# A change to a kernel

A Trainium2 kernel in raw Bass. Each change is traced through the code before it is run; then its result is given, and at the end why.

## The kernel

This version passes the check below. Lines that stand in the diff are not repeated here, as marked.

~~~python
from contextlib import ExitStack
import concourse.bass as bass
from concourse import mybir
P = 128
Q = 32
F32 = mybir.dt.float32
F32R = mybir.dt.float32r
I32 = mybir.dt.int32
ACT = mybir.ActivationFunctionType
ALU = mybir.AluOpType
PICKED = (2, 3, 17, 18, 19, 21)
def runs(fields):
    out = []
    for at, f in enumerate(fields):
        if out and out[-1][1] + out[-1][2] == f:
            out[-1][2] += 1
# ... lines 17 to 22 stand in the diff
    NF = F + 1
    H1, H2 = w_top1.shape[1], w_top2.shape[1]
    U = 4
    BS = U * P
    BLOCKS = B // BS
    NG = 4
    NCOL = 28
    CH = NCOL // 4
    UG = 8
    UNITS = P // (NG * UG)
    N1, N2 = H1 // P, H2 // P
    turned = [f for f in range(NF) if f not in PICKED]
    TG = 4
    TGROUPS = -(-len(turned) // TG)
    NT = TGROUPS * U // 2
    NP = len(PICKED)
    V = tables[PICKED[0]].shape[0]
# ... lines 40 to 48 stand in the diff
        def sb(name, shape, dt=F32):
            return ctx.enter_context(nc.sbuf_tensor(name, shape, dt))
        def psum(name, shape):
            return ctx.enter_context(nc.psum_tensor(name, shape, F32))
        def sem(name):
            return ctx.enter_context(nc.semaphore(name))
        ident = sb("ident", [P, P])
        ids_sb = sb("ids_sb", [P, B // P, F], I32)
        ids_now = sb("ids_now", [P, U, F], I32)
        rows = sb("rows", [P, U, len(turned), D])
        xt = sb("xt", [P, P, Q])
        looked = sb("looked", [P, 2, NP, BS])
        raw = sb("raw", [VP, 2, VC, D])
        tbl_hi = sb("tbl_hi", [VP, 2, VC, D], F32R)
        tbl_lo = sb("tbl_lo", [VP, 2, VC, D], F32R)
# ... lines 64 to 89 stand in the diff
        gathered = [sem(f"gathered{u}") for u in range(U)]
# ... lines 91 to 114 stand in the diff
            nc.gpsimd.affine_select(out=ident[:, :], in_=ident[:, :], compare_op=ALU.not_equal, fill=1.0,
                                    base=0, pattern=[[-1, P]], channel_multiplier=1).then_inc(ident_ready, 1)
            nc.gpsimd.iota(row_no[:, :], pattern=[[1, VC]], base=0, channel_multiplier=VC,
                           allow_small_or_imprecise_dtypes=True).then_inc(row_no_ready, 1)
            pool.wait_ge(ids_loaded, 16)
            with pool.Fori(0, BLOCKS) as s:
                for u in range(U):
                    pool.wait_ge(slot_free, U * s + u + 1)
                    nc.gpsimd.tensor_copy(ids_now[:, u, :], ids_sb[:, U * s + u, :]).then_inc(ids_copied, 1)
                    pool.wait_ge(ids_copied, U * s + u + 1)
                    pool.sem_inc(tiles_begun, 1)
                    for at, f in enumerate(turned[:-1]):
                        pool.indirect_dma_start(
                            rows[:, u, at, :], None, tables[f],
                            bass.IndirectOffsetOnAxis(ids_now[:, u, f:f + 1], 0)).then_inc(gathered[u], 16)
        @block.sync
        def _(sp):
            def load_lookup(blk, k, first=False):
                b, f = k % 2, PICKED[k]
                if not (first and k < 2):
                    sp.wait_ge(onehot_ready, VC * (NP * blk + k - before(k) + 1))
                src = tables[f].rearrange("(p c) d -> p c d", c=VC)
                most = VP // 16 * 16
                sp.dma_start(raw[0:most, b], src[0:most]).then_inc(raw_loaded[b], 16)
                sp.dma_start(raw[most:VP, b], src[most:VP]).then_inc(raw_loaded[b], 16)
                sp.dma_start(ids_row[:, b, :], ids_t[f:f + 1, bass.ds(blk * BS, BS)].broadcast_to([P, BS]))\
                    .then_inc(raw_loaded[b], 16)
            sp.dma_start(ids_sb[:, :, :], ids.rearrange("(t p) f -> p t f", p=P)).then_inc(ids_loaded, 16)
            for k in range(NP):
                load_lookup(0, k, first=True)
# ... lines 145 to 281 stand in the diff
                act.dma_start(w3[:, k:k + 1], w_top3[k * P:(k + 1) * P, :]).then_inc(wr_loaded, 16)
            for k in range(N1):
# ... lines 284 to 321 stand in the diff
                    pe.wait_ge(gathered[u], 16 * (len(turned) - 1) * (s + 1))
                    for k in range(TGROUPS):
                        m = TGROUPS * u + k
                        pe.wait_ge(t_free[m % 2], NT * s + m // 2 + 1)
                        for i in range(min(TG, len(turned) - TG * k)):
# ... lines 327 to 340 stand in the diff
                                                    xt[:, b:b + NG, 0:NCOL], start=True, stop=True)
# ... lines 342 to 377 stand in the diff
            block_steps(BLOCKS - 1, False)
_TABLES = 26
_INS = (["r_dense_features", "ids"] + [f"tbl_{f}" for f in range(_TABLES)]
        + ["W_top1", "b_top1", "W_top2", "b_top2", "W_top3"])
def kernel(**inputs):
    import numpy as np
    import concourse.bacc as bacc
    from concourse.bass_utils import run_bass_kernel_spmd
    nc = bacc.Bacc("TRN2", target_bir_lowering=False, num_devices=1)
    given = {name: np.ascontiguousarray(inputs[name]) for name in _INS}
    given["ids_t"] = np.ascontiguousarray(given["ids"].T)
    arrays, ap = {}, {}
    for name, a in given.items():
        arrays[f"in_{name}"] = a
        ap[name] = nc.dram_tensor(f"in_{name}", a.shape, mybir.dt.from_np(a.dtype), kind="ExternalInput").ap()
    out = nc.dram_tensor("out_y", (given["ids"].shape[0], 1), F32, kind="ExternalOutput").ap()
    dlrm_tower(nc, ap["r_dense_features"], ap["ids"], ap["ids_t"], [ap[f"tbl_{f}"] for f in range(_TABLES)],
               ap["W_top1"], ap["b_top1"], ap["W_top2"], ap["b_top2"], ap["W_top3"], out)
    r = run_bass_kernel_spmd(nc, [arrays], core_ids=[0])
    return r.results[0]["out_y"]
~~~

## The check

Each version is built for the chip and then run in the instruction-level simulator with its race detector on. The run must end, and the outputs must be finite and agree with the reference within bounds. A version can fail by a data race, a semaphore race, a deadlock, NaN or inf, wrong values, a read of memory that it has not written, or a refusal by the build. The simulator fills memory that was never written with NaN and refuses most reads of bytes that still belong to an earlier tile.

## Change 1, to the kernel above

~~~diff
--- before.py
+++ after.py
@@ -17,6 +17,8 @@
         else:
             out.append([at, f, 1])
     return out
+def part(n, places, i):
+    return range(n * i // places, n * (i + 1) // places)
 def dlrm_tower(nc, dense, ids, ids_t, tables, w_top1, b_top1, w_top2, b_top2, w_top3, out):
     B, D = dense.shape
     F = len(tables)
@@ -40,9 +42,12 @@
     VC = 8
     VP = V // VC
     RING = 4
-    lots = [list(range(-(-NP * u // U), -(-NP * (u + 1) // U))) for u in range(U)]
-    OH = [len(range(i, NP, 2)) for i in range(2)]
-    PER = [OH[0] + 4, OH[1] + 3]
+    LOOKS = NP * VC
+    TILE_LOOKS = LOOKS // 2 // U
+    TILE_PLACES = 2 + UNITS
+    LAYER_LOOKS = LOOKS - U * TILE_LOOKS
+    L1_PLACES = 3
+    LAYER_PLACES = 1 + N1 * L1_PLACES + 1 + N1 + 1
     assert all(tables[f].shape[0] == V for f in PICKED) and V == VC * VP and VP <= P and VC % RING == 0
     assert D == P and F < NCOL <= Q and B == BLOCKS * BS and TGROUPS * U % 2 == 0 and BLOCKS > 1
     with ExitStack() as ctx:
@@ -64,26 +69,35 @@
         ids_row = sb("ids_row", [P, 2, BS], I32)
         onehot = sb("onehot", [VP, RING, BS], F32R)
         row_no = sb("row_no", [P, VC])
-        dense_t = sb("dense_t", [P, BS])
-        feat = sb("feat", [P, CH, BS])
-        w1_pairs = sb("w1_pairs", [P, CH, H1])
-        w1_dense = sb("w1_dense", [P, 2, H1])
-        w1_x = sb("w1_x", [P, H1])
+        feat = sb("feat", [P, CH, P])
+        feat_hi = sb("feat_hi", [P, CH, BS], F32R)
+        feat_lo = sb("feat_lo", [P, CH, BS], F32R)
+        x_hi = sb("x_hi", [P, BS], F32R)
+        x_lo = sb("x_lo", [P, BS], F32R)
+        w1_hi = sb("w1_hi", [P, CH, H1], F32R)
+        w1_lo = sb("w1_lo", [P, CH, H1], F32R)
+        w1x_hi = sb("w1x_hi", [P, H1], F32R)
+        w1x_lo = sb("w1x_lo", [P, H1], F32R)
         w2 = sb("w2", [P, N1, H2])
         w3 = sb("w3", [P, N2])
         b1 = sb("b1", [P, N1])
         b2 = sb("b2", [P, N2])
         h1 = sb("h1", [P, N1, BS])
         h2 = sb("h2", [P, N2, BS])
-        y = sb("y", [1, B])
+        y = sb("y", [1, BS])
+        late = U - 2
+        assert 2 * len(turned) * D >= (CH + 2) * H1
+        w1_raw = rows[:, late:U].rearrange("p u f d -> p (u f d)")[:, 0:(CH + 2) * H1]\
+            .rearrange("p (c n) -> p c n", n=H1)
         ps_t = [psum(f"ps_t{i}", [P, TG * P]) for i in range(2)]
         ps_g = [psum(f"ps_g{i}", [P, UG, P]) for i in range(2)]
-        ps_m = [psum(f"ps_m{i}", [P, BS]) for i in range(2)]
+        ps_m, ps_l = psum("ps_m", [P, BS]), psum("ps_l", [P, BS])
         ident_zero, ident_ready = sem("ident_zero"), sem("ident_ready")
         row_no_ready = sem("row_no_ready")
         pads_ready = sem("pads_ready")
-        w1_zero, w1_loaded, w1_summed = sem("w1_zero"), sem("w1_loaded"), sem("w1_summed")
-        wx_loaded, wr_loaded = sem("wx_loaded"), sem("wr_loaded")
+        w1_zero, w1_loaded, wx_loaded = sem("w1_zero"), sem("w1_loaded"), sem("wx_loaded")
+        wx_summed, w1_hi_ready, w1_lo_ready = sem("wx_summed"), sem("w1_hi_ready"), sem("w1_lo_ready")
+        wr_loaded = sem("wr_loaded")
         ids_loaded, ids_copied = sem("ids_loaded"), sem("ids_copied")
         tiles_begun = sem("tiles_begun")
         dense_loaded = [sem(f"dense_loaded{u}") for u in range(U)]
@@ -91,24 +105,28 @@
         slot_free = sem("slot_free")
         raw_loaded = [sem(f"raw_loaded{i}") for i in range(2)]
         hi_ready, lo_ready = sem("hi_ready"), sem("lo_ready")
-        ids_ready = sem("ids_ready")
         onehot_ready = sem("onehot_ready")
         onehot_begun = sem("onehot_begun")
+        l_ready, l_free = sem("l_ready"), sem("l_free")
+        m_ready, m_free = sem("m_ready"), sem("m_free")
         filled = sem("filled")
         t_ready = [sem(f"t_ready{i}") for i in range(2)]
         t_free = [sem(f"t_free{i}") for i in range(2)]
         g_ready = sem("g_ready")
         g_free = [sem(f"g_free{i}") for i in range(2)]
-        m_ready = [sem(f"m_ready{i}") for i in range(2)]
-        m_free = [sem(f"m_free{i}") for i in range(2)]
+        f_hi_ready, f_lo_ready = sem("f_hi_ready"), sem("f_lo_ready")
         y_stored = sem("y_stored")
         block = ctx.enter_context(nc.Block())
         def pair_row(a, b):
             return D + F + a * (F - 1) - a * (a - 1) // 2 + b - a - 1
-        def m_base(i, s):
-            return PER[i] * s + OH[i]
         def before(k):
             return 2 if k >= 2 else k + NP - max(x for x in range(NP) if x % 2 == k % 2)
+        def turns_done(i, s, u):
+            return NT * s + len(range(i, TGROUPS * (u + 1), 2)) + 1
+        def tile_looks(u, i):
+            return [u * TILE_LOOKS + x for x in part(TILE_LOOKS, TILE_PLACES, i)]
+        def layer_looks(i):
+            return [U * TILE_LOOKS + x for x in part(LAYER_LOOKS, LAYER_PLACES, i)]
         @block.gpsimd
         def _(pool):
             pool.wait_ge(ident_zero, 1)
@@ -145,137 +163,195 @@
             with sp.Fori(0, BLOCKS - 1) as s:
                 for k in range(NP):
                     load_lookup(s + 1, k)
-            sp.wait_ge(y_stored, 16 * BLOCKS)
-        def move_transposed(eng, copy, parity, s, u):
-            for k in range(TGROUPS):
+            sp.wait_ge(y_stored, 16 * (BLOCKS + 1))
+        def move_transposed(eng, copy, parity, s, u, groups):
+            for k in groups:
                 m = TGROUPS * u + k
                 if m % 2 != parity:
                     continue
                 group = turned[TG * k:TG * k + TG]
-                bank = ps_t[parity]
                 eng.wait_ge(t_ready[parity], NT * s + m // 2 + 1)
-                if F in group:
-                    at = group.index(F)
-                    copy(dense_t[:, u * P:(u + 1) * P], bank[:, at * P:(at + 1) * P])
                 for at, f, n in runs(group):
                     last = copy(xt[:, :, f:f + n],
-                                bank[:, at * P:(at + n) * P].rearrange("p (f b) -> p b f", f=n))
+                                ps_t[parity][:, at * P:(at + n) * P].rearrange("p (f b) -> p b f", f=n))
                 last.then_inc(t_free[parity], 1)
-        def move_gram(eng, copy, mine, quads, s, u):
-            for v in range(UNITS):
-                eng.wait_ge(g_ready, UNITS * (U * s + u) + v + 1)
-                for q in quads:
-                    for j in range(4):
-                        src = ps_g[v % 2][Q * q:Q * q + Q, :, q * NCOL:(q + 1) * NCOL]\
-                            .rearrange("p i (c j) -> p j i c", j=4)[:, j]
-                        b = u * P + v * NG * UG + q
-                        dst = feat[Q * j:Q * j + Q, :, b:b + NG * (UG - 1) + 1:NG].rearrange("p c i -> p i c")
-                        last = copy(dst, src)
-                last.then_inc(g_free[mine], 1)
-        def move_looked(eng, copy, i, blk, base, ks):
-            for k in ks:
-                if k % 2 == i:
-                    eng.wait_ge(m_ready[i], base + k // 2 + 1)
-                    copy(looked[:, blk % 2, k, :], ps_m[i][:, :]).then_inc(m_free[i], 1)
+        def move_gram(eng, copy, mine, quads, s, u, v):
+            eng.wait_ge(g_ready, UNITS * (U * s + u) + v + 1)
+            for q in quads:
+                for j in range(4):
+                    src = ps_g[v % 2][Q * q:Q * q + Q, :, q * NCOL:(q + 1) * NCOL]\
+                        .rearrange("p i (c j) -> p j i c", j=4)[:, j]
+                    b = v * NG * UG + q
+                    dst = feat[Q * j:Q * j + Q, :, b:b + NG * (UG - 1) + 1:NG].rearrange("p c i -> p i c")
+                    last = copy(dst, src)
+            last.then_inc(g_free[mine], 1)
         @block.vector
         def _(dve):
-            def make_onehots(blk, base, ks):
-                for k in ks:
-                    r, b = NP * blk + k, k % 2
-                    dve.wait_ge(hi_ready, r + 1)
-                    nc.vector.tensor_tensor(tbl_lo[:, b], raw[:, b], tbl_hi[:, b].bitcast(F32), ALU.subtract)\
-                        .then_inc(lo_ready, 1)
-                    dve.wait_ge(ids_ready, r + 1)
-                    for c in range(VC):
-                        dve.wait_ge(onehot_begun, VC * r + c + 1)
-                        nc.vector.tensor_scalar(onehot[:, c % RING, :], ps_t[b][0:VP, :], row_no[0:VP, c:c + 1],
-                                                None, ALU.is_equal).then_inc(onehot_ready, 1)
-                move_looked(dve, nc.vector.tensor_copy, 1, blk, base, ks)
+            def move_looked(blk, k):
+                dve.wait_ge(l_ready, NP * blk + k + 1)
+                nc.vector.tensor_copy(looked[:, blk % 2, k, :], ps_l[:, :]).then_inc(l_free, 1)
+            def make_onehots(blk, chunks):
+                for x in chunks:
+                    k, c = divmod(x, VC)
+                    b = k % 2
+                    if c == 0:
+                        dve.wait_ge(hi_ready, NP * blk + k + 1)
+                        nc.vector.tensor_tensor(tbl_lo[:, b], raw[:, b], tbl_hi[:, b].bitcast(F32),
+                                                ALU.subtract).then_inc(lo_ready, 1)
+                    dve.wait_ge(onehot_begun, LOOKS * blk + x + 1)
+                    nc.vector.tensor_tensor(onehot[:, c % RING, :], ids_row[0:VP, b, :],
+                                            row_no[0:VP, c:c + 1].broadcast_to([VP, BS]),
+                                            ALU.is_equal).then_inc(onehot_ready, 1)
+                    if c == 0 and k > 0:
+                        move_looked(blk, k - 1)
             def block_steps(s, look):
                 for u in range(U):
-                    move_transposed(dve, nc.vector.tensor_copy, 0, s, u)
+                    half = TGROUPS // 2
                     if look:
-                        make_onehots(s + 1, m_base(1, s), lots[u])
-                    move_gram(dve, nc.vector.tensor_copy, 0, (0, 1), s, u)
-                at = m_base(1, s) + (OH[1] if look else 0)
-                for k, (dst, bias) in enumerate([(h1[:, 1], b1[:, 1:2]), (h1[:, 3], b1[:, 3:4]),
-                                                 (h2[:, 1], b2[:, 1:2])]):
-                    dve.wait_ge(m_ready[1], at + k + 1)
-                    nc.vector.tensor_scalar(dst, ps_m[1][:, :], bias, 0.0, ALU.add, ALU.max)\
-                        .then_inc(m_free[1], 1)
+                        make_onehots(s + 1, tile_looks(u, 0))
+                    move_transposed(dve, nc.vector.tensor_copy, 0, s, u, range(half))
+                    if look:
+                        make_onehots(s + 1, tile_looks(u, 1))
+                    move_transposed(dve, nc.vector.tensor_copy, 0, s, u, range(half, TGROUPS))
+                    dve.wait_ge(t_free[1], turns_done(1, s, u))
+                    bs = slice(u * P, (u + 1) * P)
+                    nc.vector.tensor_tensor(x_lo[:, bs], xt[:, :, F], x_hi[:, bs].bitcast(F32), ALU.subtract)
+                    for v in range(UNITS):
+                        if look:
+                            make_onehots(s + 1, tile_looks(u, 2 + v))
+                        move_gram(dve, nc.vector.tensor_copy, 0, (0, 1), s, u, v)
+                    dve.wait_ge(f_hi_ready, U * s + u + 1)
+                    nc.vector.tensor_tensor(feat_lo[:, :, bs], feat[:, :, :], feat_hi[:, :, bs].bitcast(F32),
+                                            ALU.subtract).then_inc(f_lo_ready, 1)
+                if look:
+                    for i in range(LAYER_PLACES):
+                        make_onehots(s + 1, layer_looks(i))
+                    move_looked(s + 1, NP - 1)
+                else:
+                    for k, (dst, bias) in enumerate([(h1[:, 1], b1[:, 1:2]), (h1[:, 3], b1[:, 3:4]),
+                                                     (h2[:, 1], b2[:, 1:2])]):
+                        dve.wait_ge(l_ready, NP * BLOCKS + k + 1)
+                        nc.vector.tensor_scalar(dst, ps_l[:, :], bias, 0.0, ALU.add, ALU.max)\
+                            .then_inc(l_free, 1)
             nc.vector.memset(ident[:, :], 0.0).then_inc(ident_zero, 1)
-            dve.sem_inc(slot_free, U)
+            dve.sem_inc(slot_free, late)
             dve.sem_inc(t_free[0], 1)
             dve.sem_inc(g_free[0], 2)
-            dve.sem_inc(m_free[1], 1)
+            dve.sem_inc(l_free, 1)
             dve.sem_inc(onehot_begun, RING - 1)
+            nc.vector.memset(w1_raw[:, 0:CH, :], 0.0).then_inc(w1_zero, 1)
             nc.vector.memset(xt[:, :, NF:Q], 0.0).then_inc(pads_ready, 1)
-            nc.vector.memset(w1_pairs[:, :, :], 0.0).then_inc(w1_zero, 1)
             dve.wait_ge(row_no_ready, 1)
-            for k in range(0, NP, 2):
-                make_onehots(0, 0, range(k, min(k + 2, NP)))
+            make_onehots(0, range(LOOKS // 2))
             dve.wait_ge(wx_loaded, 32)
-            nc.vector.tensor_tensor(w1_x[:, :], w1_dense[:, 0, :], w1_dense[:, 1, :], ALU.add)\
-                .then_inc(w1_summed, 1)
+            nc.vector.tensor_tensor(w1_raw[:, CH, :], w1_raw[:, CH, :], w1_raw[:, CH + 1, :], ALU.add)\
+                .then_inc(wx_summed, 1)
+            dve.wait_ge(w1_hi_ready, 2)
+            nc.vector.tensor_tensor(w1_lo[:, :, :], w1_raw[:, 0:CH, :], w1_hi[:, :, :].bitcast(F32),
+                                    ALU.subtract).then_inc(w1_lo_ready, 1)
+            nc.vector.tensor_tensor(w1x_lo[:, :], w1_raw[:, CH, :], w1x_hi[:, :].bitcast(F32), ALU.subtract)\
+                .then_inc(w1_lo_ready, 1)
+            dve.wait_ge(w1_lo_ready, 2)
+            dve.sem_inc(slot_free, U - late)
+            make_onehots(0, range(LOOKS // 2, LOOKS))
+            move_looked(0, NP - 1)
             dve.wait_ge(wr_loaded, 16 * (N1 + N2 + N2 + 1))
             with dve.Fori(0, BLOCKS - 1) as s:
                 block_steps(s, True)
             block_steps(BLOCKS - 1, False)
         @block.scalar
         def _(act):
+            def split_table(blk, k, first=False):
+                b = k % 2
+                act.wait_ge(raw_loaded[b], 48 * (len(range(b, NP, 2)) * blk + k // 2 + 1))
+                if not (first and k < 2):
+                    act.wait_ge(l_ready, NP * blk + k - before(k) + 1)
+                nc.scalar.copy(tbl_hi[:, b], raw[:, b]).then_inc(hi_ready, 1)
+            def split_tables(blk, chunks, first=False):
+                for x in chunks:
+                    if x % VC == VC // 2 and x // VC + 1 < NP:
+                        split_table(blk, x // VC + 1, first)
+            def load_dense(s, u):
+                act.dma_start(rows[:, u, len(turned) - 1, :], dense[bass.ds(s * BS + u * P, P), :])\
+                    .then_inc(dense_loaded[u], 16)
             def block_steps(s, look):
+                if look:
+                    split_table(s + 1, 0)
                 for u in range(U):
-                    move_transposed(act, nc.scalar.copy, 1, s, u)
+                    bs = slice(u * P, (u + 1) * P)
                     for i in range(2):
-                        act.wait_ge(m_free[i], m_base(i, s) + 1)
+                        if look:
+                            split_tables(s + 1, tile_looks(u, i))
+                    move_transposed(act, nc.scalar.copy, 1, s, u, range(TGROUPS - 2))
+                    act.wait_ge(l_free, NP * (s + 1) + 1)
                     for at, f, n in runs(PICKED):
                         last = nc.scalar.copy(xt[:, :, f:f + n],
-                                              looked[:, s % 2, at:at + n, u * P:(u + 1) * P]
-                                              .rearrange("p f b -> p b f"))
+                                              looked[:, s % 2, at:at + n, bs].rearrange("p f b -> p b f"))
                     last.then_inc(filled, 1)
+                    m = TGROUPS * (u + 1) - 1
+                    at = len(turned) - 1 - TG * (TGROUPS - 1)
+                    act.wait_ge(t_ready[m % 2], NT * s + m // 2 + 1)
+                    nc.scalar.copy(x_hi[:, bs], ps_t[m % 2][:, at * P:(at + 1) * P])
+                    move_transposed(act, nc.scalar.copy, 1, s, u, range(TGROUPS - 2, TGROUPS))
+                    for v in range(UNITS):
+                        if look:
+                            split_tables(s + 1, tile_looks(u, 2 + v))
+                        if v == 0:
+                            if u > 0:
+                                act.wait_ge(f_lo_ready, U * s + u)
+                            elif not look:
+                                act.wait_ge(f_lo_ready, U * s)
+                        move_gram(act, nc.scalar.copy, 1, (2, 3), s, u, v)
+                    for i in range(2):
+                        act.wait_ge(g_free[i], UNITS * (U * s + u + 1) + 2)
+                    nc.scalar.copy(feat_hi[:, :, bs], feat[:, :, :]).then_inc(f_hi_ready, 1)
                     if look:
-                        split_tables(s, u)
-                    move_gram(act, nc.scalar.copy, 1, (2, 3), s, u)
+                        load_dense(s + 1, u)
+                outs = [(h1[:, n], b1[:, n:n + 1]) for n in range(N1)] + [(h2[:, n], b2[:, n:n + 1])
+                                                                        for n in range(N2)]
+                done = (N1 + N2 + 1) * s
+                place = 0
+                if look:
+                    split_tables(s + 1, layer_looks(0))
+                    place = 1
+                for k, (dst, bias) in enumerate(outs):
+                    if not look and k % 2:
+                        continue
                     if look:
-                        act.dma_start(rows[:, u, len(turned) - 1, :],
-                                      dense[bass.ds((s + 1) * BS + u * P, P), :]).then_inc(dense_loaded[u], 16)
-                at = m_base(0, s) + (OH[0] if look else 0)
-                for k, (dst, bias) in enumerate([(h1[:, 0], b1[:, 0:1]), (h1[:, 2], b1[:, 2:3]),
-                                                 (h2[:, 0], b2[:, 0:1])]):
-                    act.wait_ge(m_ready[0], at + k + 1)
-                    nc.scalar.activation(dst, ps_m[0][:, :], ACT.Relu, bias=bias).then_inc(m_free[0], 1)
-                act.wait_ge(m_ready[0], at + 4)
-                nc.scalar.copy(y[:, bass.ds(s * BS, BS)], ps_m[0][0:1, :]).then_inc(m_free[0], 1)
-                act.wait_ge(m_free[0], at + 5)
-                act.dma_start(out[bass.ds(s * BS, BS), :].rearrange("b o -> o b"),
-                              y[:, bass.ds(s * BS, BS)]).then_inc(y_stored, 16)
-            def split_tables(s, u):
-                done = [NT * s + len([m for m in range(TGROUPS * (u + 1)) if m % 2 == i]) + 1 for i in range(2)]
-                for k in lots[u]:
-                    b = k % 2
-                    act.wait_ge(raw_loaded[b], 48 * (OH[b] * (s + 1) + k // 2 + 1))
-                    act.wait_ge(m_ready[b], m_base(b, s) + k // 2)
-                    nc.scalar.copy(tbl_hi[:, b], raw[:, b]).then_inc(hi_ready, 1)
-                    act.wait_ge(t_free[b], done[b])
-                    act.wait_ge(onehot_ready, VC * (NP * (s + 1) + k - before(k) + 1))
-                    nc.scalar.copy(ps_t[b][:, :], ids_row[:, b, :]).then_inc(ids_ready, 1)
-                move_looked(act, nc.scalar.copy, 0, s + 1, m_base(0, s), lots[u])
+                        n = L1_PLACES if k < N1 else N1 // N2
+                        if k == N1:
+                            n += 1
+                        for i in range(n):
+                            split_tables(s + 1, layer_looks(place + i))
+                        place += n
+                    done = done + 1
+                    act.wait_ge(m_ready, done)
+                    nc.scalar.activation(dst, ps_m[:, :], ACT.Relu, bias=bias).then_inc(m_free, 1)
+                if look:
+                    split_tables(s + 1, layer_looks(place))
+                    assert place + 1 == LAYER_PLACES
+                act.wait_ge(m_ready, done + 1)
+                act.wait_ge(y_stored, 16 * (s + 1))
+                nc.scalar.copy(y[:, :], ps_m[0:1, :]).then_inc(m_free, 1)
+                act.wait_ge(m_free, done + 2)
+                act.dma_start(out[bass.ds(s * BS, BS), :].rearrange("b o -> o b"), y[:, :]).then_inc(y_stored, 16)
             act.sem_inc(t_free[1], 1)
             act.sem_inc(g_free[1], 2)
-            act.sem_inc(m_free[0], 1)
-            for u in range(U):
-                act.dma_start(rows[:, u, len(turned) - 1, :], dense[u * P:(u + 1) * P, :])\
-                    .then_inc(dense_loaded[u], 16)
-            act.dma_start(w1_dense[:, 0, :], w_top1[0:D, :]).then_inc(wx_loaded, 16)
-            act.dma_start(w1_dense[:, 1, :], w_top1[w_top1.shape[0] - D:, :]).then_inc(wx_loaded, 16)
+            act.sem_inc(m_free, 1)
+            act.sem_inc(y_stored, 16)
+            for u in range(late):
+                load_dense(0, u)
+            split_table(0, 0, first=True)
+            act.dma_start(w1_raw[:, CH, :], w_top1[0:D, :]).then_inc(wx_loaded, 16)
+            act.dma_start(w1_raw[:, CH + 1, :], w_top1[w_top1.shape[0] - D:, :]).then_inc(wx_loaded, 16)
             act.wait_ge(w1_zero, 1)
             for a in range(F - 1):
                 c, j = a // 4, a % 4
-                act.dma_start(w1_pairs[Q * j + a + 1:Q * j + F, c, :],
+                act.dma_start(w1_raw[Q * j + a + 1:Q * j + F, c, :],
                               w_top1[pair_row(a, a + 1):pair_row(a, F - 1) + 1, :]).then_inc(w1_loaded, 16)
             for j in range(4):
                 n = len(range(j, F, 4))
-                act.dma_start(w1_pairs[Q * j + F:Q * j + F + 1, 0:n, :],
+                act.dma_start(w1_raw[Q * j + F:Q * j + F + 1, 0:n, :],
                               w_top1[D + j:D + F:4, :].unsqueeze(0)).then_inc(w1_loaded, 16)
             act.dma_start(w2[:, :, :], w_top2.rearrange("(k p) n -> p k n", p=P)).then_inc(wr_loaded, 16)
             for k in range(N2):
@@ -284,38 +360,35 @@
                 act.dma_start(b1[:, k:k + 1], b_top1[k * P:(k + 1) * P].unsqueeze(1)).then_inc(wr_loaded, 16)
             for k in range(N2):
                 act.dma_start(b2[:, k:k + 1], b_top2[k * P:(k + 1) * P].unsqueeze(1)).then_inc(wr_loaded, 16)
-            for k in range(NP):
-                b = k % 2
-                act.wait_ge(raw_loaded[b], 48 * (k // 2 + 1))
-                if k >= 2:
-                    act.wait_ge(m_ready[b], k // 2)
-                nc.scalar.copy(tbl_hi[:, b], raw[:, b]).then_inc(hi_ready, 1)
-                if k >= 2:
-                    act.wait_ge(onehot_ready, VC * (k - 1))
-                nc.scalar.copy(ps_t[b][:, :], ids_row[:, b, :]).then_inc(ids_ready, 1)
-                if k % 2 and k > 0:
-                    move_looked(act, nc.scalar.copy, 0, 0, 0, [k - 1])
-            if NP % 2:
-                move_looked(act, nc.scalar.copy, 0, 0, 0, [NP - 1])
+            split_tables(0, range(LOOKS // 2), first=True)
+            act.wait_ge(w1_loaded, 16 * (F - 1 + 4))
+            nc.scalar.copy(w1_hi[:, :, :], w1_raw[:, 0:CH, :]).then_inc(w1_hi_ready, 1)
+            act.wait_ge(wx_summed, 1)
+            nc.scalar.copy(w1x_hi[:, :], w1_raw[:, CH, :]).then_inc(w1_hi_ready, 1)
+            split_tables(0, range(LOOKS // 2, LOOKS), first=True)
+            act.wait_ge(w1_lo_ready, 2)
+            for u in range(late, U):
+                load_dense(0, u)
             act.wait_ge(wr_loaded, 16 * (N1 + N2 + N2 + 1))
             with act.Fori(0, BLOCKS - 1) as s:
                 block_steps(s, True)
             block_steps(BLOCKS - 1, False)
         @block.tensor
         def _(pe):
-            def look_up(blk, base, ks):
-                for k in ks:
-                    r, b = NP * blk + k, k % 2
-                    pe.wait_ge(m_free[b], base[b] + k // 2 + 1)
-                    pe.wait_ge(hi_ready, r + 1)
-                    pe.wait_ge(lo_ready, r + 1)
-                    for c in range(VC):
-                        pe.wait_ge(onehot_ready, VC * r + c + 1)
-                        nc.tensor.matmul(ps_m[b][:, :], tbl_hi[:, b, c, :], onehot[:, c % RING, :],
-                                         start=(c == 0), stop=False).then_inc(onehot_begun, 1)
-                        last = nc.tensor.matmul(ps_m[b][:, :], tbl_lo[:, b, c, :], onehot[:, c % RING, :],
-                                                start=False, stop=(c == VC - 1))
-                    last.then_inc(m_ready[b], 1)
+            def look_up(blk, chunks):
+                for x in chunks:
+                    k, c = divmod(x, VC)
+                    b = k % 2
+                    if c == 0:
+                        pe.wait_ge(l_free, NP * blk + k + 1)
+                        pe.wait_ge(lo_ready, NP * blk + k + 1)
+                    pe.wait_ge(onehot_ready, LOOKS * blk + x + 1)
+                    nc.tensor.matmul(ps_l[:, :], tbl_hi[:, b, c, :], onehot[:, c % RING, :],
+                                     start=(c == 0), stop=False).then_inc(onehot_begun, 1)
+                    last = nc.tensor.matmul(ps_l[:, :], tbl_lo[:, b, c, :], onehot[:, c % RING, :],
+                                            start=False, stop=(c == VC - 1))
+                    if c == VC - 1:
+                        last.then_inc(l_ready, 1)
             def block_steps(s, look):
                 for u in range(U):
                     pe.wait_ge(dense_loaded[u], 16 * (s + 1))
@@ -327,14 +400,16 @@
                             last = nc.tensor.transpose(ps_t[m % 2][:, i * P:(i + 1) * P],
                                                        rows[:, u, TG * k + i, :], ident[:, :])
                         last.then_inc(t_ready[m % 2], 1)
+                        if look and k == TGROUPS // 2 - 1:
+                            look_up(s + 1, tile_looks(u, 0))
                     if look:
-                        look_up(s + 1, [m_base(i, s) for i in range(2)], lots[u])
+                        look_up(s + 1, tile_looks(u, 1))
                     for i in range(2):
-                        pe.wait_ge(t_free[i], NT * s + (TGROUPS * (u + 1) + 1 - i) // 2 + 1)
+                        pe.wait_ge(t_free[i], turns_done(i, s, u))
                     pe.wait_ge(filled, U * s + u + 1)
                     for v in range(UNITS):
                         for i in range(2):
-                            pe.wait_ge(g_free[i], UNITS * U * s + UNITS * u + v + 1)
+                            pe.wait_ge(g_free[i], UNITS * (U * s + u) + v + 1)
                         for i in range(UG):
                             b = (v * UG + i) * NG
                             last = nc.tensor.matmul(ps_g[v % 2][:, i, 0:NG * NCOL], xt[:, b:b + NG, :],
@@ -342,36 +417,68 @@
                             if v == 0 and i == 0:
                                 last.then_inc(slot_free, 1)
                         last.then_inc(g_ready, 1)
-                for i in range(2):
-                    pe.wait_ge(g_free[i], UNITS * U * (s + 1) + 2)
-                at = [m_base(i, s) + (OH[i] if look else 0) for i in range(2)]
+                        if look:
+                            look_up(s + 1, tile_looks(u, 2 + v))
+                place = 0
+                count = [0, 0]
+                def layer_place():
+                    nonlocal place
+                    if look:
+                        look_up(s + 1, layer_looks(place))
+                    place += 1
+                def bank(k):
+                    if look or k % 2 == 0:
+                        pe.wait_ge(m_free, (N1 + N2 + 1) * s + count[0] + 1)
+                        count[0] += 1
+                        return ps_m, m_ready
+                    pe.wait_ge(l_free, NP * BLOCKS + count[1] + 1)
+                    count[1] += 1
+                    return ps_l, l_ready
+                def results_read():
+                    pe.wait_ge(m_free, (N1 + N2 + 1) * s + count[0] + 1)
+                    if not look:
+                        pe.wait_ge(l_free, NP * BLOCKS + count[1] + 1)
+                layer_place()
+                pe.wait_ge(f_hi_ready, U * (s + 1))
                 for n in range(N1):
-                    i = n % 2
-                    pe.wait_ge(m_free[i], at[i] + n // 2 + 1)
-                    nc.tensor.matmul(ps_m[i][:, :], w1_x[:, n * P:(n + 1) * P], dense_t[:, :],
-                                     start=True, stop=False)
+                    ps, ready = bank(n)
+                    ns = slice(n * P, (n + 1) * P)
+                    passes = [(w1x_hi[:, ns], x_hi[:, :]), (w1x_lo[:, ns], x_hi[:, :]), (w1x_hi[:, ns], x_lo[:, :])]
                     for c in range(CH):
-                        last = nc.tensor.matmul(ps_m[i][:, :], w1_pairs[:, c, n * P:(n + 1) * P],
-                                                feat[:, c, :], start=False, stop=(c == CH - 1))
-                    last.then_inc(m_ready[i], 1)
-                for i in range(2):
-                    pe.wait_ge(m_free[i], at[i] + 3)
+                        passes += [(w1_hi[:, c, ns], feat_hi[:, c, :]), (w1_lo[:, c, ns], feat_hi[:, c, :])]
+                    first_lo = len(passes)
+                    passes += [(w1_hi[:, c, ns], feat_lo[:, c, :]) for c in range(CH)]
+                    for i, (w, a) in enumerate(passes):
+                        if n == 0 and i == first_lo:
+                            pe.wait_ge(f_lo_ready, U * (s + 1))
+                        last = nc.tensor.matmul(ps[:, :], w, a, start=(i == 0), stop=(i == len(passes) - 1))
+                        if i == len(passes) - 1:
+                            last.then_inc(ready, 1)
+                        if (i + 1) % (len(passes) // L1_PLACES) == 0:
+                            layer_place()
+                layer_place()
+                results_read()
                 for n in range(N2):
+                    ps, ready = bank(N1 + n)
                     for k in range(N1):
-                        last = nc.tensor.matmul(ps_m[n][:, :], w2[:, k, n * P:(n + 1) * P], h1[:, k, :],
+                        last = nc.tensor.matmul(ps[:, :], w2[:, k, n * P:(n + 1) * P], h1[:, k, :],
                                                 start=(k == 0), stop=(k == N1 - 1))
-                    last.then_inc(m_ready[n], 1)
-                for i in range(2):
-                    pe.wait_ge(m_free[i], at[i] + 4)
+                        if k == N1 - 1:
+                            last.then_inc(ready, 1)
+                        if k % N2 == N2 - 1:
+                            layer_place()
+                for _ in range(LAYER_PLACES - place):
+                    layer_place()
+                results_read()
+                ps, ready = bank(N1 + N2)
                 for k in range(N2):
-                    last = nc.tensor.matmul(ps_m[0][0:1, :], w3[:, k:k + 1], h2[:, k, :],
+                    last = nc.tensor.matmul(ps[0:1, :], w3[:, k:k + 1], h2[:, k, :],
                                             start=(k == 0), stop=(k == N2 - 1))
-                last.then_inc(m_ready[0], 1)
-            look_up(0, [0, 0], range(NP))
+                last.then_inc(ready, 1)
+            look_up(0, range(LOOKS))
             pe.wait_ge(ident_ready, 1)
             pe.wait_ge(pads_ready, 1)
-            pe.wait_ge(w1_summed, 1)
-            pe.wait_ge(w1_loaded, 16 * (F - 1 + 4))
+            pe.wait_ge(w1_lo_ready, 2)
             pe.wait_ge(wr_loaded, 16 * (N1 + N2 + N2 + 1))
             with pe.Fori(0, BLOCKS - 1) as s:
                 block_steps(s, True)
~~~

### Trace

1. Hunks in order.
- `part` helper added. `lots/OH/PER` become `LOOKS`, `TILE_LOOKS`, `TILE_PLACES`, `LAYER_PLACES`.
- Buffers: `feat` shrinks to one tile. New: `feat_hi/lo`, `x_hi/lo`, `w1_hi/lo`, `w1x_hi/lo`. `y` shrinks. `w1_raw` is laid over `rows[:, 2:4]`. `ps_m` pair becomes `ps_m`, `ps_l`.
- Semaphores: `l_*`, `m_*`, `f_hi/lo_ready`, `wx_summed`, `w1_hi/lo_ready`; `ids_ready` goes.
- SP: the final `y_stored` count. DVE: all looks, one-hots read `ids_row`, lo parts. ACT: splits, Relu, hi parts. PE: lookups cut into chunks between other work, layer 1 in 24 passes.

2. Constants. F=26, NF=27, six picked, so `turned` has 21 entries, TGROUPS=6, NT=12, UNITS=4. The `h1[:, 3]` and `h2[:, 1]` uses give N1=4, N2=2, H1=512. LOOKS=48, TILE_LOOKS=6, TILE_PLACES=6 (one chunk per place), LAYER_LOOKS=24, LAYER_PLACES=1+12+1+4+1=19.

3. Space, in bytes per partition. ident 512, ids_now 416, rows 43008, xt 16384, looked 24576, raw and tables 24576, ids_row 4096, onehot 8192, row_no 32, feat 3584, feat_hi/lo 28672, x 4096, w1_hi/lo 28672, w1x 4096, w2 4096, h1 8192, h2 4096, y 2048, small 32. Sum 209376, plus 104·B/128 for ids_sb. The Trainium skill gives about 208 KiB usable. Does it fit? B=4096 adds 3328: 212704, about 100 spare. The earlier version needs 175072+4B+104·B/128, which already rules out B=8192. A B between 4608 and 7680 would overflow now; B is not printed. A power of two fits, narrowly. PSUM: 2 (ps_t) + 4 (ps_g) + 1 + 1 = 8 banks.

4. `w1_raw` over slots 2 and 3. Can a gather land before the weights are split? Pool waits `slot_free >= U*s+u+1`, so u=2 needs 3; DVE gives `late`=2 first and the other 2 only after `dve.wait_ge(w1_lo_ready, 2)`. DVE had waited `w1_hi_ready` 2, covering the ACT reads. `load_dense` for 2 and 3 follows ACT's own `w1_lo_ready` wait. Could PE's increment make 3 instead? PE's first gram matmul needs `t_free[0]` from DVE's `block_steps`, behind that `sem_inc`. Ordered.
The memset covers chunks 0..6 and the DMAs into them wait `w1_zero`; rows CH and CH+1 are written only by the wx DMAs, waited with 32. The DVE re-read of `w1_raw[:, CH]` is behind `w1_hi_ready`, which ACT gives after `wx_summed`.

5. One-hot. `ids_ready` and its PSUM copy are gone: who orders the `ids_row` read? `hi_ready` at c==0 comes after ACT's `raw_loaded` wait of 48, all three DMAs. SP reloads only after `onehot_ready` for look r-2. The operands are int32 and a broadcast fp32 column, both from partition 0; VectorE converts integers to fp32, exact here.
Ring: onehot x needs `onehot_begun >= x+1` with 3 preset, hence hi matmuls through x-3; in-order matmuls make both reads of x-4 done.

6. `ps_l`. PE look r waits `l_free >= r+1` (preset 1 plus r moves). DVE issues onehot 8k, then `move_looked(k-1)`, which waits for chunk 8k-1, whose onehot is already issued. No cycle. `split_table` k waits `l_ready` for look k-2, so neither table half is overwritten early.

7. Startup by hand. ACT: table 0, DMAs, tables 1, 2, 3 (x=4, 12, 20; tables 2 and 3 wait for `l_ready` 1 and 2). DVE: onehots 0..23, then the wx sum. ACT splits w1, then waits `wx_summed`; DVE waits `w1_hi_ready`. At x=24 table 3 is already done; tables 4 and 5 follow. It ends.

8. Tile trip, look. DVE place x=6u+i precedes PE's use: chunk 6u after group 2, 6u+1 after group 5, 6u+2+v after gram v. DVE at x=16 (u=2, v=2) waits for chunk 15, after PE gram 1, which the two preset `g_free` credits allow. At x=8 (u=1, v=0) chunk 7 comes before the grams, and all DVE turns precede it. Table 1 is split at u=0 v=2, table 2 at u=2 i=0 needing look 0 (chunk 7, tile 1). No cycle.

9. `x_hi`, `x_lo`. Group 5 of tile u has m=6u+5, odd, at=20-20=0, so ACT reads its own bank `ps_t[1]` before the `t_free` increment. DVE waits `turns_done(1,s,u)`=12s+3(u+1)+1, the count after that copy. Can ACT overwrite `xt[:, :, F]` next tile during the `x_lo` read? Its group 5 follows PE group 4, which needs DVE's group 2 move, issued after `x_lo`.

10. Single `feat`. ACT copies after both `g_free` reach 4(4s+u+1)+2; DVE subtracts after `f_hi_ready`. ACT's next writes wait `f_lo_ready >= 4s+u` for u>0. For u=0 with `look` there is no wait: is s=1 a race? In the previous block PE waited `f_lo_ready >= U*(s+1)` in n=0, and ACT then waited `m_ready`; this orders it. DVE's own writes are behind `f_hi_ready`. All 28 columns, 4 quads, 128 places are written.

11. Layer. 3+14+7=24 passes; places at i=7, 15, 23, so 1+12+1+4+1=19 on PE. ACT: 1, 4·3, then 3 and 2, then 1: the assert holds. The interleaved lookups write `ps_l`, so `first_mm` there cannot clear the bits of `ps_m`. `x_lo` has no semaphore, but `f_hi_ready` follows `g_free[0]`, later on DVE. ACT's place-3 split (x=28) precedes the DVE use at x=32; the x=36 split, at place 10, needs look 3, done at place 6.
`m_free`: preset 1, seven uses a block; waits 7s+count+1 match. Last block: m uses 0, 2, 4, final; `ps_l` takes 1, 3, 5 with base 6·BLOCKS, and DVE's `l_ready` matches.

12. `y`: ACT waits 16(s+1) with 16 preset, and SP waits 16(BLOCKS+1); counts agree. The Trainium skill says a DMA semaphore must be 0 at first use; here an engine has preset it to 16. The increment precedes every DMA on the same engine and no wait depends on a partial value, so it appears to affect no order.

13. Removed waits: PE's end-of-block `g_free` and `w1_loaded` are replaced by `f_hi_ready` and `w1_lo_ready`. `ps_g` is read by both engines in different quadrants. The three-product split drops only lo·lo terms, so values should hold.

14. No fault followed to a failure. Residual risks are the margin of about 100 bytes and the preset `y_stored`. The riskiest new access is the `w1_raw` overlay, closed by `dve.wait_ge(w1_lo_ready, 2)` before `dve.sem_inc(slot_free, U - late)`. The version is expected to pass.

Verdict before the run: it passes the check (chance of passing: 77 in 100).

### Result

The version passed the check.

## Why change 1 passed

A near version failed with a data race:

~~~text
RaceCondition: Single-core race (core 0)
READ(feat) without proper synchronization with prior op WRITE(feat) which is Activation instruction #79, but this READ is only synchronized with Activation instructions through #77.
Prior Instruction I-1510 : ACT TensorCopy wait:S[g_ready]>=R[Activation_tmp_1507] out=[dt.float32@feat_set+66:[[896, 32], [4, 8], [128, 7]]] in=[dt.float32@ps_g0_set+65592:[[1024, 32], [128, 8], [4, 7]]] 
Current Instruction I-1536 : ACT TensorCopy wait:S[g_free0]>=R[Activation_tmp_1533] out=[dt.float32r@feat_hi_set:[[3584, 128], [512, 7], [1, 128]]] in=[dt.float32@feat_set:[[896, 128], [1, 896]]]  update:S[f_hi_ready]++1
~~~

From that version to this one:

~~~diff
--- before.py
+++ after.py
@@ -199,10 +199,10 @@
                         nc.vector.tensor_tensor(tbl_lo[:, b], raw[:, b], tbl_hi[:, b].bitcast(F32),
                                                 ALU.subtract).then_inc(lo_ready, 1)
-                    if c == 2 and k > 0:
-                        move_looked(blk, k - 1)
                     dve.wait_ge(onehot_begun, LOOKS * blk + x + 1)
                     nc.vector.tensor_tensor(onehot[:, c % RING, :], ids_row[0:VP, b, :],
                                             row_no[0:VP, c:c + 1].broadcast_to([VP, BS]),
                                             ALU.is_equal).then_inc(onehot_ready, 1)
+                    if c == 0 and k > 0:
+                        move_looked(blk, k - 1)
             def block_steps(s, look):
                 for u in range(U):
@@ -303,5 +303,6 @@
                                 act.wait_ge(f_lo_ready, U * s)
                         move_gram(act, nc.scalar.copy, 1, (2, 3), s, u, v)
-                    act.wait_ge(g_free[0], UNITS * (U * s + u + 1) + 2)
+                    for i in range(2):
+                        act.wait_ge(g_free[i], UNITS * (U * s + u + 1) + 2)
                     nc.scalar.copy(feat_hi[:, :, bs], feat[:, :, :]).then_inc(f_hi_ready, 1)
                     if look:
~~~

The riskiest spot is ACT reading its own fresh writes. `move_gram(act, nc.scalar.copy, 1, (2, 3), s, u, v)` writes half of `feat`, and `nc.scalar.copy(feat_hi[:, :, bs], feat[:, :, :])` then reads all of it on the same engine.

The near version waited only on `g_free[0]`, which DVE increments. Its message names the pair: write I-1510 on ACT, read I-1536 on ACT, the latter waiting only on `g_free0`. I-1510 writes at `feat_set+66`; with `b = v * NG * UG + q`, 66 is v=2, q=2. That fits the code: before gram 3 PE waits for `g_free[1]` to reach `UNITS * (U * s + u) + 4`. With 2 preset, this covers ACT's moves for v=0 and v=1, so DVE's increment for v=3 carries that order to ACT. ACT's v=2 and v=3 moves are covered by nothing.

This version waits on both: `act.wait_ge(g_free[i], UNITS * (U * s + u + 1) + 2)`. `g_free[1]` is incremented by the last copy of each ACT `move_gram`, so all four moves are complete.

The rule, from the message: issue order on one engine other than TensorE does not order a write before a later read. The Trainium skill's VectorE page agrees: AWS's compiler treats a same-engine read-after-write as needing a semaphore.

The moved `move_looked` call has no part in this message.

The trace in hindsight. The forecast was right. Step 10 decided it: it names "both g_free" and the target 4(4s+u+1)+2, which is the closing line, though it does not say that ACT's own count is needed for ACT's own writes.

Step 4 is false at "rows CH and CH+1 are written only by the wx DMAs": DVE also writes row CH with its sum, `nc.vector.tensor_tensor(w1_raw[:, CH, :], ...)`, which `wx_summed` orders before ACT's read.

The space sum of 209376 recounts. B is not printed, so the margin of about 100 bytes was a guess; the pass shows only that the kernel fitted. The preset `y_stored` passed the simulator; on a chip it is not run, and the skill's rule of 0 at first DMA use stays open.

To carry over. When an added copy reads a buffer that two engines fill, check that a wait or an explicit drain covers its own engine's writes, and a wait the other engine's.
